# A change to a kernel

A Trainium2 kernel in Tile for eight cores. Each change is traced through the code before it is run; then its result is given, and at the end why.

## The inputs

From the reference program:

~~~python
kernel_name = 'mk_macaron_d1_jaxref_r8_d86179'
~~~

The reference program's inputs, by name, type and shape, before any split over the cores:

~~~text
L0_attn_x: bfloat16 [2, 1024, 128]
L0_attn_W_kv_down: bfloat16 [128, 128]
L0_attn_W_k_up: bfloat16 [128, 128]
L0_attn_W_v_up: bfloat16 [128, 128]
L0_attn_W_q: bfloat16 [128, 128]
L0_attn_W_q_rope: bfloat16 [128, 32]
L0_attn_W_k_rope: bfloat16 [128, 32]
L0_attn_W_o: bfloat16 [128, 128]
L0_ffn_gate_weight: bfloat16 [32, 128]
L0_ffn_gate_up_proj: bfloat16 [32, 192, 128]
L0_ffn_down_proj: bfloat16 [32, 128, 96]
~~~

## The kernel

This version passes the check below. Parts that the changes do not touch are left out, as marked.

~~~python
import numpy as np
import ml_dtypes
import concourse.bass as bass
from concourse import mybir
BF = mybir.dt.bfloat16
F = mybir.dt.float32
I32 = mybir.dt.int32
H = mybir.dt.float16
ACT = mybir.ActivationFunctionType
OP = mybir.AluOpType
AX = mybir.AxisListType
GROUPS = [list(range(8))]
P = 128
SCALE = 1.0 / float(np.sqrt(40.0))
BIG = -30000.0
SAFE = 60.0
# ... lines 17 to 20 left out
def _tables():
# ... lines 22 to 24 left out
    pcf = np.zeros((8, P, 264), np.float32)
    pcb = np.zeros((8, P, P), np.float32)
    il = np.arange(16)
    for c in range(8):
        t = 8 * np.arange(P) + c
        pcf[c, :, 0:128] = 1.0
        for base in (32, 96):
            for half in (0, 16):
                pcf[c, base + half:base + half + 16, 0:128] = cos[t].T
                pcf[c, base + half:base + half + 16, 128:256] = sin[t].T
        pcf[c, :, 256:264] = (np.arange(8) < c).astype(np.float32)[None, :]
# ... lines 36 to 50 left out
    cb[:, 148:276] = np.repeat(cb[:, 128:132], 32, axis=1)
    bf = ml_dtypes.bfloat16
    return pcf, pcb.astype(bf), cb.astype(bf)
class S:
    pass
def ln(nc, wk, x, xn, epst, mhalf):
    st = wk.tile([P, 6], F, name="ln_st")
    mv = wk.tile([P, 2], F, name="ln_mv")
    rs = wk.tile([P, 1], F, name="ln_rs")
    nc.vector.bn_stats(out=st[:], in_=x)
    nc.vector.bn_aggr(out=mv[:], in_=st[:])
    nc.gpsimd.tensor_scalar(out=rs[:], in0=mv[:, 1:2], scalar1=EPS, scalar2=None, op0=OP.add)
    nc.gpsimd.tensor_tensor(out=rs[:], in0=rs[:], in1=mhalf, op=OP.pow)
    nc.vector.tensor_scalar(out=xn, in0=x, scalar1=mv[:, 0:1], scalar2=rs[:], op0=OP.subtract, op1=OP.mult)
def load(tc, s, ins, cp):
    nc = tc.nc
    pcf_h, pcb_h, cb_h = [nc.inline_tensor(a, name=n) for a, n in zip(_tables(), ("t_pcf", "t_pcb", "t_cb"))]
    s.xb = cp.tile([P, 2, P], BF, name="xb")
    s.cb = cp.tile([P, 276], BF, name="cb")
    s.pcf = cp.tile([P, 264], F, name="pcf")
# ... lines 71 to 74 left out
    s.wd = cp.tile([P, P], BF, name="wd")
    s.up = cp.tile([P, 288], BF, name="up")
    s.wq = cp.tile([P, P], BF, name="wq")
    s.wqr = cp.tile([P, 32], BF, name="wqr")
    s.wop = cp.tile([P, 4, P], BF, name="wop")
    gu = ins["L0_ffn_gate_up_proj"]
    for g, eng in enumerate((nc.scalar, nc.sync)):
        eng.dma_start(out=s.wg[:, g, :, :], in_=gu[:, g * 96:(g + 1) * 96, :].rearrange("e (kj s) d -> e kj s d", s=3))
    pid = nc.sync.partition_id()
    nc.sync.dma_start(out=s.xb[:], in_=ins["L0_attn_x"].rearrange("b (i c) d -> i b c d", c=8)[:, :, bass.ds(pid, 1), :])
    s.warm = cp.tile([P, 1], F, name="warm")
    s.cf = cp.tile([P, P], F, name="cf")
    nc.vector.memset(s.warm[:], 0.0)
    nc.scalar.activation(out=s.warm[:], in_=s.warm[:], func=ACT.Silu)
# ... lines 89 to 100 stand in the diff
    nc.gpsimd.memset(s.mhalf[:], -0.5)
    nc.gpsimd.memset(s.cf[:], 1.0)
    nc.gpsimd.affine_select(out=s.cf[:], in_=s.cf[:], pattern=[[-1, P]], base=0, channel_multiplier=1, compare_op=OP.is_equal, fill=0.0)
    s.idt = cp.tile([P, P], BF, name="idt")
    nc.vector.tensor_copy(out=s.idt[:], in_=s.cf[:])
    s.one = cp.tile([P, P], BF, name="one")
    nc.vector.memset(s.one[:], 1.0)
    nc.vector.memset(s.wop[:].rearrange("p a b -> p (a b)").bitcast(F), 0.0)
    s.idb = s.idt[:]
    s.onesb = s.one[:]
    s.ub = s.cb[:, 0:128]
    s.mq = s.cb[:, 128:132]
    s.mrhs = s.cb[:, 132:148]
    s.mqx = s.cb[:, 148:276]
def load_late(tc, ins, s):
    wo = ins["L0_attn_W_o"].rearrange("(g h r) d -> h r g d", h=4, r=8)
    for h in range(4):
        tc.nc.sync.dma_start(out=s.wop[h * 32:h * 32 + 8, :, :], in_=wo[h])
def bcast(tc, dst, src, pat, view=None, stream=None):
    with tc.collective(replica_groups=GROUPS, shared_outs=[dst], sems=1, stream=stream) as cc:
        (recv,) = cc.sems
        n = cc.remote_dma_broadcast_einops(dst if view is None else view, src, remote_sem=recv, repeat=pat)
        cc.wait_inc(recv, n, acquire=[dst])
def route_local(nc, s, wk, ps, xnt32, mask, em, rec):
    pl = ps.tile([P, 32], F, tag="misc", name="pl")
# ... lines 126 to 133 left out
    nc.vector.tensor_tensor(out=mask, in0=rep[:], in1=lg[:], op=OP.not_equal)
# ... lines 135 to 137 left out
    nc.vector.tensor_scalar(out=nm[:], in0=m8[:, 0:1], scalar1=-0.5, scalar2=None, op0=OP.mult)
    nc.scalar.activation(out=th[:], in_=lg[:], func=ACT.Tanh, scale=0.5, bias=nm[:])
    nc.vector.tensor_scalar(out=td[:], in0=th[:], scalar1=-1.0, scalar2=1.0, op0=OP.mult, op1=OP.add)
    nc.vector.reciprocal(out=td[:], in_=td[:])
    nc.vector.scalar_tensor_tensor(out=td[:], in0=th[:], scalar=1.0, in1=td[:], op0=OP.add, op1=OP.mult)
    nc.vector.scalar_tensor_tensor(out=em, in0=td[:], scalar=1.0, in1=mask, op0=OP.mult, op1=OP.mult, accum_out=sm[:])
    nc.vector.reciprocal(out=rec, in_=sm[:])
    nc.vector.tensor_scalar(out=rec, in0=rec, scalar1=0.5, scalar2=None, op0=OP.mult)
def route_global(nc, s, wk, ps, mall, b, em, wexp):
    pp = ps.tile([P, 32], F, tag="misc", name="pp")
    seq = [(s.lm[:, r, :], mall(r, b)) for r in range(8)]
    if b:
        seq += [(s.onesb, mall(r, 0)) for r in range(8)]
    for k, (a, m) in enumerate(seq):
        nc.tensor.matmul(pp[:], lhsT=a, rhs=m, start=(k == 0), stop=(k == len(seq) - 1))
    wkx = wk.tile([P, 32, 4], H, name="wkx")
    nc.vector.scalar_tensor_tensor(out=wkx[:], in0=pp[:, :, None].to_broadcast([P, 32, 4]), scalar=127.5, in1=em[:, :, None].to_broadcast([P, 32, 4]), op0=OP.is_lt, op1=OP.mult)
    pe = ps.tile([P, P], F, tag="misc", name="pe")
    nc.tensor.matmul(pe[:], lhsT=wkx[:].rearrange("p e k -> p (e k)"), rhs=s.idb, start=True, stop=True)
    nc.scalar.copy(out=wexp, in_=pe[:])
def chunk_w(s, gu, j):
    return s.wt[:].rearrange("p r f -> p (r f)")[:, bass.ds(gu * 24 + j, P, step=48)]
def general(tc, s, outs):
    nc = tc.nc
    with tc.sbuf_pool(name="g_c", bufs=1) as gp, tc.sbuf_pool(name="g_w", bufs=2) as wk, tc.psum_pool(name="g_ps", bufs=2) as ps:
        xt = gp.tile([P, 2, P], F, name="g_x")
        nc.vector.tensor_copy(out=xt[:], in_=s.xb[:])
        def lnt(b, xnt, xnt32=None):
            xn = wk.tile([P, P], F, name="g_xn")
            ln(nc, wk, xt[:, b, :], xn[:], None, s.mhalf[:])
            pt = ps.tile([P, P], F, tag="misc", name="g_pt")
            nc.tensor.transpose(pt[:], xn[:], s.cf[:])
            nc.scalar.copy(out=xnt, in_=pt[:])
            if xnt32 is not None:
                nc.vector.tensor_copy(out=xnt32, in_=pt[:])
        def moe():
            mask = gp.tile([P, 2, 32], BF, name="g_mask")
            mall = gp.tile([P, 8, 2, 32], BF, name="g_mall")
            em = gp.tile([P, 2, 32], F, name="g_em")
            rec = gp.tile([P, 2], F, name="g_rec")
            xnt = gp.tile([P, 2, P], H, name="g_xnt")
            for b in range(2):
                x32 = wk.tile([P, P], F, name="g_x32")
                lnt(b, xnt[:, b, :], x32[:])
                route_local(nc, s, wk, ps, x32[:], mask[:, b, :], em[:, b, :], rec[:, b:b + 1])
            bcast(tc, mall[:], mask[:], "R p b e -> S p R b e")
            for b in range(2):
                wexp = wk.tile([P, P], H, name="g_wexp")
                route_global(nc, s, wk, ps, lambda r, bb: mall[:, r, bb, :], b, em[:, b, :], wexp[:])
                hw = wk.tile([P, 24, P], BF, name="g_hw")
                for j in range(24):
                    pgu = ps.tile([P, 2, P], F, tag="misc", name="g_pgu")
# ... lines 190 to 195 left out
                    nc.vector.tensor_mul(hw[:, j, :], h[:], wexp[:])
                po = ps.tile([P, P], F, tag="misc", name="g_po")
                for j in range(24):
                    nc.tensor.matmul(po[:], lhsT=hw[:, j, :], rhs=chunk_d(s, j), start=(j == 0), stop=(j == 23))
                nc.vector.scalar_tensor_tensor(out=xt[:, b, :], in0=po[:], scalar=rec[:, b:b + 1], in1=xt[:, b, :], op0=OP.mult, op1=OP.add)
        def attn():
# ... lines 202 to 204 left out
            nc.vector.reduce_sum(out=cv[:], in_=s.pcf[:, 256:264], axis=AX.X)
            nc.vector.tensor_scalar(out=iv[:], in0=iv[:], scalar1=cv[:], scalar2=-3.0e37, op0=OP.is_gt, op1=OP.mult)
            kl = gp.tile([P, 2, 2, P], H, name="g_kl")
            ql = gp.tile([P, 2, 2, P], H, name="g_ql")
            vl = gp.tile([P, 2, P], H, name="g_vl")
            ka = gp.tile([P, 8, 2, 2, P], H, name="g_ka")
            va = gp.tile([P, 8, 2, P], H, name="g_va")
            for b in range(2):
                xnt = wk.tile([P, P], H, name="g_xa")
                lnt(b, xnt[:])
                for base, dst in ((0, kl), (3, ql)):
                    pk = ps.tile([P, 3, P], F, tag="misc", name="g_pk")
                    for a in range(3):
                        nc.tensor.matmul(pk[:, a, :], lhsT=s.wkq[:, base + a, :], rhs=xnt[:], start=(a == 0), stop=(a == 2), skip_group_check=True)
                    ms = wk.tile([P, P], F, name="g_ms")
                    nk = wk.tile([P, 2, P], F, name="g_nk")
                    nc.vector.tensor_mul(ms[:], pk[:, 2, :], s.pcf[:, 128:256])
                    nc.vector.tensor_mul(nk[:], pk[:, 0:2, :], s.pcf[:, None, 0:128].to_broadcast([P, 2, P]))
                    nc.vector.tensor_add(dst[:, b], nk[:], ms[:, None, :].to_broadcast([P, 2, P]))
                pv = ps.tile([P, P], F, tag="misc", name="g_pv")
                nc.tensor.matmul(pv[:], lhsT=xnt[:], rhs=s.wv[:], start=True, stop=True)
                nc.scalar.copy(out=vl[:, b, :], in_=pv[:])
            bcast(tc, ka[:].rearrange("p r b a t -> p r (b a t)"), kl[:].rearrange("p b a t -> p (b a t)"), "R p f -> S p R f")
            bcast(tc, va[:].rearrange("p r b t -> p r (b t)"), vl[:].rearrange("p b t -> p (b t)"), "R p f -> S p R f")
            for b in range(2):
                at = wk.tile([P, 16, 32], BF, name="g_at")
                nc.vector.memset(at[:], 0.0)
                for h in range(16):
                    g, h4 = h // 4, h % 4
                    a, r0 = g // 2, (g % 2) * 64
                    qh = wk.tile([P, P], H, name="g_qh")
                    nc.vector.tensor_mul(qh[r0:r0 + 64], ql[r0:r0 + 64, b, a, :], s.mq[r0:r0 + 64, h4:h4 + 1].to_broadcast([64, P]))
                    sc = wk.tile([P, 8, P], F, name="g_sc")
                    for c4 in range(2):
                        pq = ps.tile([P, 4, P], F, tag="misc", name="g_pq")
                        nc.tensor.matmul(pq[:], lhsT=qh[r0:r0 + 64], rhs=ka[r0:r0 + 64, c4 * 4:c4 * 4 + 4, b, a, :], start=True, stop=True)
                        nc.vector.tensor_add(sc[:, c4 * 4:c4 * 4 + 4, :], pq[:], iv[:, c4 * 4:c4 * 4 + 4, :])
                    mx = wk.tile([P, 1], F, name="g_mx")
                    nc.vector.tensor_reduce(out=mx[:], in_=sc[:], axis=AX.XY, op=OP.max)
                    nc.vector.tensor_scalar(out=mx[:], in0=mx[:], scalar1=-1.0, scalar2=None, op0=OP.mult)
# ... lines 245 to 247 left out
                    pw = ps.tile([P, 8, P], BF, tag="misc", name="g_pw")
                    for c in range(8):
                        nc.tensor.transpose(pw[:, c, :], w[:, c, :], s.idb)
                    wt = wk.tile([P, 8, P], BF, name="g_wt")
                    nc.vector.tensor_copy(out=wt[:], in_=pw[:])
                    po = ps.tile([P, 8], F, tag="misc", name="g_pav")
# ... lines 254 to 256 left out
                    nc.vector.tensor_scalar(out=at[:, h, 0:8], in0=po[:], scalar1=sm[:], scalar2=None, op0=OP.mult)
                pa = ps.tile([P, 4, P], BF, tag="misc", name="g_pa")
                for g in range(4):
                    nc.tensor.transpose(pa[:, g, :], at[:, 4 * g:4 * g + 4, :].rearrange("p a b -> p (a b)"), s.idb)
                att = wk.tile([P, 4, P], BF, name="g_att")
                nc.vector.tensor_copy(out=att[:], in_=pa[:])
                po2 = ps.tile([P, P], F, tag="misc", name="g_po2")
# ... lines 264 to 269 left out
        for b in range(2):
            fb = wk.tile([P, P], BF, name="g_fb")
            fa = gp.tile([P, 8, P], BF, name=f"g_fa{b}")
            nc.vector.tensor_copy(out=fb[:], in_=xt[:, b, :])
            bcast(tc, fa[:], fb[:], "R p d -> S p R d")
            nc.sync.dma_start(out=outs[0][b].rearrange("(i c) d -> i c d", c=8), in_=fa[:])
def route_local(nc, s, wk, ps, xnt32, mask, em, rec):
    fin = route_mask(nc, s, wk, ps, xnt32, mask)
    fin(em, rec)
def route_mask(nc, s, wk, ps, xnt32, mask):
    pl = ps.tile([P, 32], F, tag="misc", name="pl")
    nc.tensor.matmul(pl[:], lhsT=xnt32, rhs=s.gt[:], start=True, stop=True)
    m8 = wk.tile([P, 8], F, name="m8")
    lg = wk.tile([P, 32], F, name="lg")
    rep = wk.tile([P, 32], F, name="rep")
    nc.vector.max(out=m8[:], in_=pl[:])
    nc.vector.tensor_copy(out=lg[:], in_=pl[:])
    nc.vector.match_replace(out=rep[:], in_to_replace=m8[:], in_values=lg[:], imm_value=-3.0e38)
    nc.vector.tensor_tensor(out=mask, in0=rep[:], in1=lg[:], op=OP.not_equal)
    def fin(em, rec):
        nm = wk.tile([P, 1], F, name="nm")
        th = wk.tile([P, 32], F, name="th")
        td = wk.tile([P, 32], F, name="td")
        sm = wk.tile([P, 1], F, name="sm")
        nc.vector.tensor_scalar(out=nm[:], in0=m8[:, 0:1], scalar1=-0.5, scalar2=None, op0=OP.mult)
        nc.scalar.activation(out=th[:], in_=lg[:], func=ACT.Tanh, scale=0.5, bias=nm[:])
        nc.vector.tensor_scalar(out=td[:], in0=th[:], scalar1=-1.0, scalar2=1.0, op0=OP.mult, op1=OP.add)
        nc.vector.reciprocal(out=td[:], in_=td[:])
        nc.vector.scalar_tensor_tensor(out=td[:], in0=th[:], scalar=1.0, in1=td[:], op0=OP.add, op1=OP.mult)
        nc.vector.scalar_tensor_tensor(out=em, in0=td[:], scalar=1.0, in1=mask, op0=OP.mult, op1=OP.mult, accum_out=sm[:])
        nc.vector.reciprocal(out=rec, in_=sm[:])
    return fin
def route_global(nc, s, wk, ps, mall, b, em, wexp):
    pp = ps.tile([P, 32], F, tag="misc", name="pp")
    ms = wk.tile([P, 8, 32], BF, name="msel")
    nc.vector.tensor_mul(ms[:], mall(slice(0, 8), b), s.ltx[:])
    seq = [(s.ub, mall(r, b)) for r in range(8)]
    if b:
        seq += [(s.onesb, mall(r, 0)) for r in range(8)]
    seq += [(s.idb, ms[:, r, :]) for r in range(8)]
    for k, (a, m) in enumerate(seq):
        nc.tensor.matmul(pp[:], lhsT=a, rhs=m, start=(k == 0), stop=(k == len(seq) - 1))
    wkx = wk.tile([P, 32, 4], H, name="wkx")
    nc.vector.scalar_tensor_tensor(out=wkx[:], in0=pp[:, :, None].to_broadcast([P, 32, 4]), scalar=127.5, in1=em[:, :, None].to_broadcast([P, 32, 4]), op0=OP.is_lt, op1=OP.mult)
    pe = ps.tile([P, P], F, tag="misc", name="pe")
    nc.tensor.matmul(pe[:], lhsT=wkx[:].rearrange("p e k -> p (e k)"), rhs=s.idb, start=True, stop=True)
    nc.scalar.copy(out=wexp, in_=pe[:])
# ... lines 317 to 320 left out
def rope_k(nc, wk, cs, n, m, out):
    ms = wk.tile([P, P], H, name="ms")
    nk = wk.tile([P, 2, P], H, name="nk")
    nc.vector.tensor_mul(ms[:], m, cs[:, 1, :])
    nc.vector.tensor_mul(nk[:], n, cs[:, 0:1, :].to_broadcast([P, 2, P]))
    for a in range(2):
        nc.vector.tensor_add(out(a), nk[:, a, :].rearrange("p (kb il) -> p kb il", il=16), ms[:].rearrange("p (kb il) -> p kb il", il=16))
def rope_q(nc, wk, cs, n, m, out):
    mq = wk.tile([P, P], H, name="mq")
    nq = wk.tile([P, 2, P], H, name="nq")
    nc.vector.tensor_mul(mq[:], m, cs[:, 1, :])
    nc.vector.tensor_mul(nq[:], n, cs[:, 0:1, :].to_broadcast([P, 2, P]))
    nc.vector.tensor_add(out, nq[:], mq[:, None, :].to_broadcast([P, 2, P]))
class Attention:
    def __init__(self, nc, tc, s, cp, wk, ps, cc, b, sems):
        self.nc, self.tc, self.s, self.wk, self.ps, self.cc, self.b = nc, tc, s, wk, ps, cc, b
        self.kl = cp.tile([P, 2, P], H, name=f"kl{b}")
        self.vl = cp.tile([P, P], H, name=f"vl{b}")
        self.ql = cp.tile([P, 2, P], H, name=f"ql{b}")
        self.qblk = cp.tile([P, 2, 4, P], H, name=f"qblk{b}")
        self.kall = [cp.tile([P, 8, P], H, name=f"kall{b}{a}") for a in range(2)]
# ... lines 342 to 349 stand in the diff
        for a in range(2):
            for kbs in ((0,), (1, 7), (2, 6), (3, 5)):
                self.tiles.append([(kb, a) for kb in kbs])
        self.tiles.append([(4, 0), (4, 1)])
        self.av = None
        self.live = {}
    def dsts(self):
        return [t[:] for t in (*self.kall, self.vall, self.sall)]
    def kview(self, a):
        return self.kl[:, a, :].rearrange("p (il kb) -> p kb il", kb=8)
    def send_k(self, a):
        gather(self.cc, self.sems[a], self.kall[a][:], self.kl[:, a, :], "R p f -> S p R f")
# ... lines 362 to 378 stand in the diff
                                      self.s.mqx.rearrange("p (h t) -> p h t", t=32)[:, :, None, :].to_broadcast([P, 4, 4, 32]))
# ... lines 380 to 386 stand in the diff
    def scores(self, n):
        nc, s = self.nc, self.s
        sc = self.ps.tile([P, 2, 512], F, tag="sc", name="sc", bufs=2)
        wt = self.wk.tile([P, 2, 512], BF, name="wt", bufs=3)
        lay, off = [], 0
        for kb, a in self.tiles[n]:
            nq = P - 16 * kb
            lay.append((kb, a, off, nq))
            off += 4 * nq
        for k, (kb, a, off, nq) in enumerate(lay):
            for gp in range(2):
                r = slice(64 * gp, 64 * gp + 64)
                o = sc[:, gp, off:off + 4 * nq].rearrange("p (h q) -> p h q", h=4)
                nc.tensor.matmul(o, lhsT=self.kall[a][:].rearrange("p r f -> p (r f)")[r, bass.ds(kb, P, step=8)], rhs=self.qblk[r, a, :, 16 * kb:P], start=(k == 0), stop=False, skip_group_check=True, tile_position=(64 * gp, 0))
        for k, (kb, a, off, nq) in enumerate(lay):
            for gp in range(2):
                r = slice(64 * gp, 64 * gp + 64)
                o = sc[:, gp, off:off + 4 * nq].rearrange("p (h q) -> p h q", h=4)
                nc.tensor.matmul(o[:, :, 0:16], lhsT=s.pcb[r, :], rhs=s.mrhs[r, None, :].to_broadcast([64, 4, 16]), start=False, stop=(k == len(lay) - 1), skip_group_check=True, tile_position=(64 * gp, 0))
        nc.scalar.activation(out=wt[:], in_=sc[:], func=ACT.Exp, scale=self.sct[:])
        self.live[n] = (wt, lay)
    def values(self, n):
        nc = self.nc
        wt, lay = self.live.pop(n)
        if self.av is None:
            self.av = self.ps.tile([P, 4, P], F, tag="av", name=f"av{self.b}", bufs=2)
        for k, (kb, a, off, nq) in enumerate(lay):
            for gp in range(2):
                g = 2 * a + gp
                for h in range(4):
                    nc.tensor.matmul(self.av[32 * h:32 * h + 32, g, 16 * kb:P], lhsT=self.vaug[:, kb, 4 * g + h, :], rhs=wt[:, gp, off + h * nq:off + (h + 1) * nq],
                                     start=(n == 0 and k == 0 and gp == 0), stop=(n == len(self.tiles) - 1 and k == len(lay) - 1 and gp == 1), skip_group_check=True, tile_position=(0, 32 * h))
    def finish(self, xin, xout):
        nc, s, wk = self.nc, self.s, self.wk
        t1 = wk.tile([P, 16, 32], F, name="t1")
        nc.vector.transpose(out=t1[:].rearrange("p a b -> p (a b)"), in_=self.av[:].rearrange("p a b -> p (a b)"))
        rc = wk.tile([P, 16], F, name="rc")
        nc.vector.reciprocal(out=rc[:], in_=t1[:, :, 8])
        nc.vector.tensor_mul(s.apad[:, :, 0:8], t1[:, :, 0:8], rc[:, :, None].to_broadcast([P, 16, 8]))
        at = wk.tile([P, 512], H, name="at")
        nc.vector.transpose(out=at[:], in_=s.apad[:].rearrange("p a b -> p (a b)"))
        po = self.ps.tile([P, P], F, tag="misc", name="pwo")
        for g in range(4):
            nc.tensor.matmul(po[:], lhsT=at[:, g * P:(g + 1) * P], rhs=s.wop[:, g, :], start=(g == 0), stop=(g == 3))
        nc.vector.tensor_add(xout, po[:], xin)
class Moe:
    def __init__(self, nc, s, cp, wk, ps, tag):
        self.nc, self.s, self.wk, self.ps = nc, s, wk, ps
        self.h = cp.tile([P, 24, P], H, name="h" + tag)
        self.hw = cp.tile([P, 24, P], H, name="hw" + tag)
        self.wexp = cp.tile([P, P], H, name="wexp" + tag)
        self.em = cp.tile([P, 32], F, name="em" + tag)
        self.rec = cp.tile([P, 1], F, name="rec" + tag)
        self.tag = tag
    def hidden(self, q, xnt, act=False):
        nc = self.nc
        pg = self.ps.tile([P, 2, 4, P], F, tag="sc", name="sc_gu", bufs=2)
        for gu in range(2):
            for j in range(4):
                nc.tensor.matmul(pg[:, gu, j, :], lhsT=chunk_w(self.s, gu, 4 * q + j), rhs=xnt, start=(j == 0), stop=(j == 3), skip_group_check=True)
        if act:
            sg = self.wk.tile([P, 4, P], H, name="sgh")
            uu = self.wk.tile([P, 4, P], H, name="uuh")
            nc.scalar.activation(out=sg[:], in_=pg[:, 0], func=ACT.Silu)
            nc.scalar.copy(out=uu[:], in_=pg[:, 1])
            nc.vector.tensor_mul(self.h[:, 4 * q:4 * q + 4, :], uu[:], sg[:])
        else:
            sg = self.wk.tile([P, 4, P], F, name="sg")
            nc.scalar.activation(out=sg[:], in_=pg[:, 0], func=ACT.Silu)
            nc.vector.tensor_mul(self.h[:, 4 * q:4 * q + 4, :], pg[:, 1], sg[:])
    def weigh(self, q, pool=False):
        (self.nc.gpsimd if pool else self.nc.vector).tensor_mul(self.hw[:, 4 * q:4 * q + 4, :], self.h[:, 4 * q:4 * q + 4, :], self.wexp[:, None, :].to_broadcast([P, 4, P]))
    def down(self, q):
        if q == 0:
            self.po = self.ps.tile([P, P], F, tag="misc", name="po")
        for j in range(4 * q, 4 * q + 4):
            self.nc.tensor.matmul(self.po[:], lhsT=self.hw[:, j, :], rhs=chunk_d(self.s, j), start=(j == 0), stop=(j == 23))
    def add(self, xin, xout):
        self.nc.vector.scalar_tensor_tensor(out=xout, in0=self.po[:], scalar=self.rec[:], in1=xin, op0=OP.mult, op1=OP.add)
def gather(cc, sem, dst, src, pat, view=None):
    n = cc.remote_dma_broadcast_einops(dst if view is None else view, src, remote_sem=sem, repeat=pat)
    cc.wait_inc(sem, n, acquire=[dst])
def fast(tc, s, ins, outs, cp, wk, ps):
    nc = tc.nc
    s.apad = cp.tile([P, 16, 32], H, name="apad")
    x1 = cp.tile([P, P], F, name="x1")
    x2 = cp.tile([P, P], F, name="x2")
    fb = [cp.tile([P, P], BF, name=f"fb{b}") for b in range(2)]
    fa = [cp.tile([P, 8, P], BF, name=f"fa{b}") for b in range(2)]
    s.wt = [cp.tile([P, 8, 256], BF, name=f"wt{k}") for k in range(3)]
    wtl = cp.tile([P, 3, 16, 2, 8], BF, name="wtl")
    s.dt = cp.tile([P, 24, P], BF, name="dt")
    dtp = cp.tile([P, 3, P], BF, name="dtp")
    s.gt = cp.tile([P, 32], F, name="gt")
# ... lines 481 to 488 stand in the diff
    def stats(x, tag):
        st = wk.tile([P, 6], F, name="ln_st")
        mv = cp.tile([P, 2], F, name="mv_" + tag)
        nc.vector.bn_stats(out=st[:], in_=x)
        nc.vector.bn_aggr(out=mv[:], in_=st[:])
        return mv
    def rstd(mv, tag):
        rs = cp.tile([P, 1], F, name="rs_" + tag)
        nc.gpsimd.tensor_scalar(out=rs[:], in0=mv[:, 1:2], scalar1=EPS, scalar2=None, op0=OP.add)
        nc.gpsimd.tensor_tensor(out=rs[:], in0=rs[:], in1=s.mhalf[:], op=OP.pow)
        return rs
    def norm(x, mv, rs):
        xn = wk.tile([P, P], F, name="xn")
        nc.vector.tensor_scalar(out=xn[:], in0=x, scalar1=mv[:, 0:1], scalar2=rs[:], op0=OP.subtract, op1=OP.mult)
        return xn
    def flip(xn):
        pt = ps.tile([P, P], F, tag="misc", name="ptx")
        nc.tensor.transpose(pt[:], xn[:], s.cf[:])
        return pt
    def f16(pt, tag, copy):
        xnt = cp.tile([P, P], H, name="xnt_" + tag)
        copy(out=xnt[:], in_=pt[:])
        return xnt
    def f32(pt, tag):
        x32 = cp.tile([P, P], F, name="x32_" + tag)
        nc.vector.tensor_copy(out=x32[:], in_=pt[:])
        return x32
    def emit(b, sem):
        gather(cc, sem, fa[b][:], fb[b][:], "R p d -> S p R d")
        nc.sync.dma_start(out=outs[0][b].rearrange("(i c) d -> i c d", c=8), in_=fa[b][:])
    a1 = Attention(nc, tc, s, cp, wk, ps, None, 1, None)
    a0 = Attention(nc, tc, s, cp, wk, ps, None, 0, None)
    shared = [t[:] for t in (*s.wt, s.dt, *mall, *fa)] + a1.dsts() + a0.dsts()
    dtl = nc.dram_tensor("down_t", [P, 3, P], BF)
    with tc.collective(replica_groups=GROUPS, shared_outs=shared, sems=16) as cc, tc.manual_schedule():
        S = list(cc.sems)
        a1.cc = a0.cc = cc
        a1.sems, a0.sems = S[8:12], S[12:16]
        load(tc, s, ins, cp)
# ... lines 528 to 534 stand in the diff
            for g in range(2):
# ... lines 536 to 549 stand in the diff
        pd = ps.tile([P, 3, P], BF, tag="misc", name="pd")
# ... lines 551 to 589 stand in the diff
            for a in range(3):
                nc.tensor.matmul(pk[:, a, :], lhsT=s.wkq[:, a, :], rhs=xnt, start=(a == 0), stop=False, skip_group_check=True)
            nc.tensor.matmul(pk[:, 3, :], lhsT=xnt, rhs=s.wv[:], start=False, stop=True, skip_group_check=True)
            return pk
        def queries(xnt):
            pq = ps.tile([P, 3, P], F, tag="misc", name="pq")
# ... lines 596 to 681 stand in the diff
        wsq = cp.tile([P, 2], F, name="wsq")
        ones32 = cp.tile([P, P], F, name="ones32")
# ... lines 684 to 736 stand in the diff
        m3.weigh(5)
        m3.down(4)
# ... lines 739 to 744 stand in the diff
    with tc.sbuf_pool(name="cp", bufs=1) as cp:
        with tc.sbuf_pool(name="wk", bufs=2) as wk, tc.psum_pool(name="ps", bufs=2) as ps:
            s = S()
            fine = fast(tc, s, ins, outs, cp, wk, ps)
        flag = nc.values_load(fine[0:1, 0:1], min_val=0, max_val=1)
        with tc.If(flag < 1):
            general(tc, s, outs)
~~~

## The check

Each version is built for the chip and then run in the instruction-level simulator with its race detector on. The run must end, and the outputs must be finite and agree with the reference within bounds. A version can fail by a data race, a semaphore race, a deadlock, NaN or inf, wrong values, a read of memory that it has not written, or a refusal by the build. The simulator fills memory that was never written with NaN and refuses most reads of bytes that still belong to an earlier tile. Tile gives a tile its slot at its first write; tiles of one tag take their slots in the order in which the code first writes them, while other ready work may be reordered; a deadlock over slots is found when the kernel is built.

## Change 1, to the kernel above

~~~diff
--- before.py
+++ after.py
@@ -89,12 +89,12 @@
     nc.scalar.dma_start(out=s.gw[:], in_=ins["L0_ffn_gate_weight"][:, :])
     nc.scalar.dma_start(out=s.dn[:], in_=ins["L0_ffn_down_proj"].rearrange("e d f -> d e f"))
     nc.scalar.dma_start(out=s.cb[:], in_=cb_h[:, :])
+    nc.scalar.dma_start(out=s.wq[:], in_=ins["L0_attn_W_q"][:, :])
     nc.sync.dma_start(out=s.pcf[:], in_=pcf_h[bass.ds(pid, 1), :, :].rearrange("o p w -> (o p) w"))
     nc.sync.dma_start(out=s.wd[:], in_=ins["L0_attn_W_kv_down"][:, :])
     nc.sync.dma_start(out=s.up[:, 0:128], in_=ins["L0_attn_W_k_up"][:, :])
     nc.sync.dma_start(out=s.up[:, 128:256], in_=ins["L0_attn_W_v_up"][:, :])
     nc.sync.dma_start(out=s.up[:, 256:288], in_=ins["L0_attn_W_k_rope"][:, :])
-    nc.sync.dma_start(out=s.wq[:], in_=ins["L0_attn_W_q"][:, :])
     nc.sync.dma_start(out=s.wqr[:], in_=ins["L0_attn_W_q_rope"][:, :])
     nc.sync.dma_start(out=s.pcb[:], in_=pcb_h[bass.ds(pid, 1), :, :].rearrange("o p w -> (o p) w"))
     s.mhalf = cp.tile([P, 1], F, name="mhalf")
@@ -342,8 +342,9 @@
         self.vall = cp.tile([P, 8, P], H, name=f"vall{b}")
         self.vaug = cp.tile([P, 8, 16, 32], H, name=f"vaug{b}")
         self.st = cp.tile([P, 4], F, name=f"st{b}")
-        self.sall = cp.tile([P, 8, 4], F, name=f"sall{b}")
-        self.smx = cp.tile([P, 4], F, name=f"smx{b}")
+        self.ns = 3 if b else 1
+        self.sall = cp.tile([P, 8, self.ns], F, name=f"sall{b}")
+        self.smx = cp.tile([P, self.ns], F, name=f"smx{b}")
         self.sct = cp.tile([P, 1], F, name=f"sct{b}")
         self.sems = sems
         self.tiles = []
@@ -362,17 +363,19 @@
     def send_v(self):
         gather(self.cc, self.sems[2], self.vall[:], self.vl[:].rearrange_multi_partition("(kb il) d -> kb il d", il=16), "R kb il d -> S R il kb d",
                view=self.vall[:].rearrange_multi_partition("(r il) kb d -> r il kb d", il=16))
-    def square(self, k):
-        if k == 0:
-            self.sq = self.wk.tile([P, 4, P], BF, name="sq")
+    def norms(self, k, eng):
+        nc = self.nc
         src = (self.kl, self.ql)[k]
-        self.nc.gpsimd.tensor_mul(self.sq[:, 2 * k:2 * k + 2, :], src[:], src[:])
-    def norms(self):
-        self.pn = self.ps.tile([P, 4, P], F, tag="misc", name="pn")
-        self.nc.tensor.matmul(self.pn[:], lhsT=self.s.onesb, rhs=self.sq[:], start=True, stop=True)
+        sq = self.wk.tile([P, 2, P], BF, name="sq")
+        eng.tensor_mul(sq[:], src[:], src[:])
+        pn = self.ps.tile([P, 2, P], F, tag="misc", name="pn")
+        nc.tensor.matmul(pn[:], lhsT=self.s.onesb, rhs=sq[:], start=True, stop=True)
+        return pn
+    def largest(self, k, pn):
+        k = self.ns if k else 0
+        self.nc.vector.tensor_reduce(out=self.st[:, k:k + 1], in_=pn[:], axis=AX.XY, op=OP.max)
     def send_stats(self):
-        self.nc.vector.tensor_reduce(out=self.st[:, 0:2], in_=self.pn[:].rearrange("p (k a) t -> p k a t", k=2), axis=AX.XY, op=OP.max)
-        gather(self.cc, self.sems[3], self.sall[:], self.st[:], "R p f -> S p R f")
+        gather(self.cc, self.sems[3], self.sall[:], self.st[:, 0:self.ns], "R p f -> S p R f")
     def spread_q(self):
         for a in range(2):
             self.nc.vector.tensor_mul(self.qblk[:, a].rearrange("p h (x t) -> p h x t", t=32), self.ql[:, a, :].rearrange("p (x t) -> p x t", t=32)[:, None].to_broadcast([P, 4, 4, 32]),
@@ -380,7 +383,7 @@
     def bound(self):
         nc = self.nc
         nc.vector.tensor_reduce(out=self.smx[:], in_=self.sall[:].rearrange("p r f -> p f r"), axis=AX.X, op=OP.max)
-        nc.vector.tensor_scalar(out=self.sct[:], in0=self.smx[:, 0:1], scalar1=self.smx[:, 1:2], scalar2=SAFE * SAFE, op0=OP.mult, op1=OP.is_le)
+        nc.vector.tensor_scalar(out=self.sct[:], in0=self.smx[:, 0:1], scalar1=self.st[:, self.ns:self.ns + 1], scalar2=SAFE * SAFE, op0=OP.mult, op1=OP.is_le)
     def fill_v(self):
         for half in range(2):
             self.nc.gpsimd.tensor_copy(out=self.vaug[:, 4 * half:4 * half + 4, :, 0:8], in_=self.vall[:, 4 * half:4 * half + 4, :].rearrange("p k (h r) -> p k h r", r=8))
@@ -481,8 +484,8 @@
     s.ltx = cp.tile([P, 8, 32], BF, name="ltx")
     s.wkq = cp.tile([P, 6, P], H, name="wkq")
     s.wv = cp.tile([P, P], H, name="wv")
-    mask = [cp.tile([P, 32], BF, name=f"mask{k}") for k in range(2)]
-    mall = [cp.tile([P, 8, 32], BF, name=f"mall{k}") for k in range(2)]
+    mask = [cp.tile([P, 32 + k], BF, name=f"mask{k}") for k in range(2)]
+    mall = [cp.tile([P, 8, 32 + k], BF, name=f"mall{k}") for k in range(2)]
     m1, m3 = (Moe(nc, s, cp, wk, ps, k) for k in "13")
     at = {}
     ones = float(np.array([0x3C003C00], np.uint32).view(np.float32)[0])
@@ -528,7 +531,6 @@
         nc.vector.memset(s.apad[:].rearrange("p a b -> p (a b)").bitcast(F), 0.0)
         nc.vector.memset(s.wkq[:, 2, :], 0.0)
         nc.vector.memset(s.wkq[:, 5, :], 0.0)
-        nc.vector.memset(a0.st[:, 2:4], 0.0)
         nc.gpsimd.memset(a1.vaug[:].rearrange("p a b c -> p (a b c)").bitcast(F), ones)
         def wflip(k, copy):
             pw = ps.tile([P, 2, 16, 8], BF, tag="misc", name="pw")
@@ -536,14 +538,21 @@
                 nc.tensor.transpose(pw[:, g, :, :].rearrange("p a b -> p (a b)"), s.wg[:, g, k, :], s.idb)
             copy(out=wtl[:, k].rearrange("p e g j -> p g e j"), in_=pw[:])
             gather(cc, S[k], s.wt[k][:], wtl[:, k].rearrange("p e g j -> p (e g j)"), "R p f -> S p R f")
+        dw = ps.tile([P, 4, P], F, tag="av", name="dw", bufs=2)
+        def keep_warm(n):
+            for k in range(n):
+                nc.tensor.matmul(dw[:, 0, :], lhsT=s.idb, rhs=s.idb, start=True, stop=True)
+        keep_warm(9)
         wflip(0, nc.vector.tensor_copy)
         mva = stats(s.xb[:, 0, :], "a")
         rsa = rstd(mva, "a")
         wflip(1, nc.scalar.copy)
+        keep_warm(4)
         wflip(2, nc.scalar.copy)
         pg = ps.tile([P, 32], BF, tag="misc", name="pg")
         nc.tensor.transpose(pg[:], s.gw[:], s.idb[0:32, 0:32])
         nc.scalar.copy(out=s.gt[:], in_=pg[:])
+        keep_warm(6)
         mvc = stats(s.xb[:, 1, :], "c")
         rsc = rstd(mvc, "c")
         dnv = s.dn[:].rearrange("p e f -> p (e f)")
@@ -551,39 +560,43 @@
         for k in range(3):
             nc.tensor.transpose(pd[:, k, :], dnv[:, bass.ds(k, P, step=3)], s.idb)
         nc.scalar.mul(out=dtp[:], in_=pd[:], mul=0.5)
+        keep_warm(3)
         wdt = cp.tile([P, P], BF, name="wdt")
         pw = ps.tile([P, P], BF, tag="misc", name="pwd")
         nc.tensor.transpose(pw[:], s.wd[:], s.idb)
         nc.scalar.copy(out=wdt[:], in_=pw[:])
+        keep_warm(8)
         xa = norm(s.xb[:, 0, :], mva, rsa)
         pt = flip(xa)
         xnta = f16(pt, "a", nc.scalar.copy)
-        x32a = f32(pt, "a")
+        x32a = f32(flip(xa), "a")
         xc = norm(s.xb[:, 1, :], mvc, rsc)
+        nc.vector.tensor_reduce(out=a1.st[:, 1:3], in_=wtl[:].rearrange("p s e g j -> p g (s e) j"), axis=AX.XY, op=OP.max, apply_absolute_value=True)
         nc.sync.dma_start(out=dtl[:, :, :], in_=dtp[:])
         load_late(tc, ins, s)
+        nc.gpsimd.tensor_copy(out=s.ltx[:], in_=s.pcf[:, 256:264, None].to_broadcast([P, 8, 32]))
+        cs = s.pcf[:, 0:256].rearrange("p (k t) -> p k t", k=2)
+        cs16 = cp.tile([P, 2, P], H, name="cs16")
+        nc.gpsimd.tensor_copy(out=cs16[:], in_=cs)
+        kv = s.wkq[:].rearrange("p a (c r) -> p a c r", r=64)
+        nc.gpsimd.tensor_scalar(out=kv[:, 3:5, :, 0:32], in0=s.wq[:].rearrange("p (a c r) -> p a c r", a=2, c=2), scalar1=SCALE, scalar2=None, op0=OP.mult)
         fin1 = route_mask(nc, s, wk, ps, x32a[:], mask[0][:])
+        gather(cc, S[4], mall[0][:], mask[0][:], "R p e -> S p R e")
         m1.hidden(0, xnta[:])
-        nc.gpsimd.tensor_copy(out=s.ltx[:], in_=s.pcf[:, 256:264, None].to_broadcast([P, 8, 32]))
-        gather(cc, S[4], mall[0][:], mask[0][:], "R p e -> S p R e")
         pc = flip(xc)
         xntc = f16(pc, "c", nc.scalar.copy)
         pf = ps.tile([P, 288], F, tag="misc", name="pf")
         nc.tensor.matmul(pf[:], lhsT=wdt[:], rhs=s.up[:], start=True, stop=True)
-        kv = s.wkq[:].rearrange("p a (c r) -> p a c r", r=64)
-        nc.gpsimd.tensor_scalar(out=kv[:, 3:5, :, 0:32], in0=s.wq[:].rearrange("p (a c r) -> p a c r", a=2, c=2), scalar1=SCALE, scalar2=None, op0=OP.mult)
         for a in range(2):
             nc.gpsimd.tensor_scalar(out=kv[:, 3 + a, :, 32:64], in0=s.wqr[:, None, :].to_broadcast([P, 2, 32]), scalar1=SCALE, scalar2=None, op0=OP.mult)
         nc.gpsimd.tensor_scalar(out=kv[:, 5, :, 32:48], in0=s.wqr[:, None, 16:32].to_broadcast([P, 2, 16]), scalar1=-SCALE, scalar2=None, op0=OP.mult)
         nc.gpsimd.tensor_scalar(out=kv[:, 5, :, 48:64], in0=s.wqr[:, None, 0:16].to_broadcast([P, 2, 16]), scalar1=SCALE, scalar2=None, op0=OP.mult)
-        cs = s.pcf[:, 0:256].rearrange("p (k t) -> p k t", k=2)
-        cs16 = cp.tile([P, 2, P], H, name="cs16")
-        nc.gpsimd.tensor_copy(out=cs16[:], in_=cs)
+        m1.hidden(1, xnta[:])
         nc.scalar.copy(out=kv[:, 0:2, :, 0:32], in_=pf[:, 0:128].rearrange("p (a c r) -> p a c r", a=2, c=2))
         nc.scalar.copy(out=kv[:, 0:2, :, 32:64], in_=pf[:, None, None, 256:288].to_broadcast([P, 2, 2, 32]))
-        nc.vector.tensor_scalar(out=kv[:, 2, :, 32:48], in0=pf[:, None, 272:288].to_broadcast([P, 2, 16]), scalar1=-1.0, scalar2=None, op0=OP.mult)
-        nc.vector.tensor_copy(out=kv[:, 2, :, 48:64], in_=pf[:, None, 256:272].to_broadcast([P, 2, 16]))
-        nc.vector.tensor_copy(out=s.wv[:], in_=pf[:, 128:256])
+        nc.scalar.mul(out=kv[:, 2, :, 32:48], in_=pf[:, None, 272:288].to_broadcast([P, 2, 16]), mul=-1.0)
+        nc.scalar.copy(out=kv[:, 2, :, 48:64], in_=pf[:, None, 256:272].to_broadcast([P, 2, 16]))
+        nc.scalar.copy(out=s.wv[:], in_=pf[:, 128:256])
         fin1(m1.em[:], m1.rec[:])
         def keys(xnt):
             pk = ps.tile([P, 4, P], F, tag="misc", name="pk")
@@ -596,86 +609,81 @@
             for a in range(3):
                 nc.tensor.matmul(pq[:, a, :], lhsT=s.wkq[:, 3 + a, :], rhs=xnt, start=(a == 0), stop=(a == 2), skip_group_check=True)
             return pq
-        m1.hidden(1, xnta[:])
+        m1.hidden(2, xnta[:], act=True)
         pk = keys(xntc[:])
         pk16 = cp.tile([P, 3, P], H, name="pk16")
         nc.scalar.copy(out=pk16[:], in_=pk[:, 0:3, :])
         nc.scalar.copy(out=a1.vl[:], in_=pk[:, 3, :])
-        pq = queries(xntc[:])
-        pq16 = cp.tile([P, 3, P], H, name="pq16")
-        nc.scalar.copy(out=pq16[:], in_=pq[:])
+        m1.hidden(3, xnta[:])
         rope_k(nc, wk, cs16, pk16[:, 0:2, :], pk16[:, 2, :], a1.kview)
         gather(cc, S[3], s.dt[:], dtl[:, :, :].rearrange("(q j) k d -> q (j k) d", j=8), "R q a d -> S R q a d", view=s.dt[:].rearrange_multi_partition("(r q) a d -> r q a d", q=16))
         a1.send_k(0)
         a1.send_k(1)
         a1.send_v()
-        a1.square(0)
-        m1.hidden(2, xnta[:], act=True)
-        rope_q(nc, wk, cs16, pq16[:, 0:2, :], pq16[:, 2, :], a1.ql[:])
-        a1.square(1)
-        nc.vector.tensor_reduce(out=a1.st[:, 2:4], in_=wtl[:].rearrange("p s e g j -> p g (s e) j"), axis=AX.XY, op=OP.max, apply_absolute_value=True)
-        m1.hidden(3, xnta[:])
-        a1.norms()
-        a1.send_stats()
+        pq = queries(xntc[:])
+        pq16 = cp.tile([P, 3, P], H, name="pq16")
+        nc.scalar.copy(out=pq16[:], in_=pq[:])
         route_global(nc, s, wk, ps, lambda r, _: mall[0][:, r, :], 0, m1.em[:], m1.wexp[:])
         m1.hidden(4, xnta[:], act=True)
+        pn = a1.norms(0, nc.gpsimd)
         m1.weigh(0)
         m1.weigh(1, pool=True)
         m1.hidden(5, xnta[:])
         nc.scalar.activation(out=s.warm[:], in_=s.warm[:], func=ACT.Exp)
-        a1.spread_q()
         m1.weigh(2)
         m1.weigh(3, pool=True)
+        a1.largest(0, pn)
+        a1.send_stats()
         m1.weigh(4)
         m1.weigh(5)
+        for q in range(6):
+            m1.down(q)
+        rope_q(nc, wk, cs16, pq16[:, 0:2, :], pq16[:, 2, :], a1.ql[:])
+        pn = a1.norms(1, nc.vector)
+        a1.fill_v()
+        a1.spread_q()
+        a1.scores(0)
+        a1.largest(1, pn)
         a1.bound()
-        for q in range(4):
-            m1.down(q)
-        a1.scores(0)
-        m1.down(4)
-        m1.down(5)
+        m1.add(s.xb[:, 0, :], x1[:])
         a1.scores(1)
-        a1.fill_v()
-        m1.add(s.xb[:, 0, :], x1[:])
         mvd = stats(x1[:], "d")
         rsd = rstd(mvd, "d")
         nc.gpsimd.memset(a0.vaug[:].rearrange("p a b c -> p (a b c)").bitcast(F), ones)
         a1.values(0)
-        a1.scores(2)
         xd = norm(x1[:], mvd, rsd)
         pt = flip(xd)
         xntd = f16(pt, "d", nc.vector.tensor_copy)
-        a1.values(1)
+        a1.scores(2)
         pk = keys(xntd[:])
         pq = queries(xntd[:])
-        nc.scalar.copy(out=a0.vl[:], in_=pk[:, 3, :])
+        a1.values(1)
         a1.scores(3)
         rope_k(nc, wk, cs, pk[:, 0:2, :], pk[:, 2, :], a0.kview)
-        a0.send_v()
         a0.send_k(0)
         a0.send_k(1)
-        a0.square(0)
+        pn = a0.norms(0, nc.vector)
+        nc.scalar.copy(out=a0.vl[:], in_=pk[:, 3, :])
+        a0.largest(0, pn)
+        a0.send_stats()
+        a0.send_v()
+        rope_q(nc, wk, cs, pq[:, 0:2, :], pq[:, 2, :], a0.ql[:])
         a1.values(2)
-        rope_q(nc, wk, cs, pq[:, 0:2, :], pq[:, 2, :], a0.ql[:])
-        nc.vector.tensor_mul(a0.sq[:, 2:4, :], a0.ql[:], a0.ql[:])
-        a0.norms()
         a1.scores(4)
-        a0.send_stats()
+        pn = a0.norms(1, nc.vector)
         a0.spread_q()
+        a0.largest(1, pn)
+        a0.bound()
+        nc.vector.tensor_copy(out=mask[1][:, 32:33], in_=a0.sct[:])
         a0.fill_v()
         a1.values(3)
         a1.scores(5)
         a1.values(4)
         a1.scores(6)
         a1.values(5)
-        a1.scores(7)
+        a0.scores(0)
         a1.values(6)
-        a1.scores(8)
-        a0.bound()
-        a0.scores(0)
-        a1.values(7)
         a0.scores(1)
-        a1.values(8)
         mn = cp.tile([P, 4], F, name="mn")
         fine0 = cp.tile([P, 1], F, name="fine0")
         fine = cp.tile([P, 1], I32, name="fine")
@@ -684,53 +692,51 @@
         def filled(k):
             pc = ps.tile([P, 32], F, tag="misc", name="pc")
             for r in range(8):
-                nc.tensor.matmul(pc[:], lhsT=s.onesb, rhs=mall[k][:, r, :], start=(r == 0), stop=(r == 7))
+                nc.tensor.matmul(pc[:], lhsT=s.onesb, rhs=mall[k][:, r, 0:32], start=(r == 0), stop=(r == 7))
             nc.vector.tensor_reduce(out=mn[:, k:k + 1], in_=pc[:], axis=AX.X, op=OP.min)
         nc.gpsimd.memset(ones32[:], 1.0)
         for n in range(9):
             a0.values(n)
             if n < 7:
                 a0.scores(n + 2)
-            if n == 1:
-                a1.finish(s.xb[:, 1, :], fb[1][:])
-                emit(1, S[7])
+            else:
+                a1.scores(n)
             if n == 3:
                 filled(0)
-                nc.vector.tensor_mul(wsq[:], a1.smx[:, 2:4], a1.smx[:, 2:4])
+                nc.vector.tensor_mul(wsq[:], a1.smx[:, 1:3], a1.smx[:, 1:3])
             if n == 5:
                 pw2 = ps.tile([P, 2], F, tag="misc", name="pw2")
                 nc.tensor.matmul(pw2[:], lhsT=ones32[:], rhs=wsq[:], start=True, stop=True)
                 nc.vector.tensor_copy(out=wsq[:], in_=pw2[:])
-                nc.vector.tensor_mul(mn[:, 2:3], a0.sct[:], a1.sct[:])
                 nc.vector.tensor_scalar(out=mn[:, 3:4], in0=wsq[:, 0:1], scalar1=wsq[:, 1:2], scalar2=(60000.0 / 128.0) ** 2, op0=OP.mult, op1=OP.is_le)
-                nc.vector.tensor_mul(mn[:, 2:3], mn[:, 2:3], mn[:, 3:4])
-                nc.vector.scalar_tensor_tensor(out=fine0[:], in0=mn[:, 0:1], scalar=127.5, in1=mn[:, 2:3], op0=OP.is_ge, op1=OP.mult)
+                nc.vector.scalar_tensor_tensor(out=fine0[:], in0=mn[:, 0:1], scalar=127.5, in1=mn[:, 3:4], op0=OP.is_ge, op1=OP.mult)
+                nc.vector.tensor_mul(mask[1][:, 32:33], a0.sct[:], a1.sct[:])
+        a0.finish(x1[:], x2[:])
         nc.scalar.activation(out=s.warm[:], in_=s.warm[:], func=ACT.Silu)
-        a0.finish(x1[:], x2[:])
         mve = stats(x2[:], "e")
         rse = rstd(mve, "e")
+        a1.values(7)
+        a1.values(8)
         xe = norm(x2[:], mve, rse)
         pt = flip(xe)
         xnte = f16(pt, "e", nc.scalar.copy)
-        x32e = f32(pt, "e")
-        fin3 = route_mask(nc, s, wk, ps, x32e[:], mask[1][:])
+        x32e = f32(flip(xe), "e")
+        fin3 = route_mask(nc, s, wk, ps, x32e[:], mask[1][:, 0:32])
         gather(cc, S[5], mall[1][:], mask[1][:], "R p e -> S p R e")
         m3.hidden(0, xnte[:])
         m3.hidden(1, xnte[:], act=True)
         fin3(m3.em[:], m3.rec[:])
+        route_global(nc, s, wk, ps, lambda r, _: mall[1][:, r, 0:32], 0, m3.em[:], m3.wexp[:])
         m3.hidden(2, xnte[:])
-        route_global(nc, s, wk, ps, lambda r, _: mall[1][:, r, :], 0, m3.em[:], m3.wexp[:])
+        m3.weigh(0)
         m3.hidden(3, xnte[:], act=True)
-        m3.weigh(0)
         m3.weigh(1, pool=True)
-        filled(1)
         m3.weigh(2)
         m3.hidden(4, xnte[:], act=True)
         m3.down(0)
         m3.down(1)
         m3.down(2)
         m3.weigh(3)
-        nc.vector.tensor_scalar(out=fine[:], in0=mn[:, 1:2], scalar1=127.5, scalar2=fine0[:], op0=OP.is_ge, op1=OP.mult)
         m3.hidden(5, xnte[:])
         m3.down(3)
         m3.weigh(4)
@@ -739,6 +745,12 @@
         m3.down(5)
         m3.add(x2[:], fb[0][:])
         emit(0, S[6])
+        a1.finish(s.xb[:, 1, :], fb[1][:])
+        emit(1, S[7])
+        filled(1)
+        nc.vector.tensor_reduce(out=mn[:, 2:3], in_=mall[1][:, :, 32:33], axis=AX.XY, op=OP.min)
+        nc.vector.tensor_mul(mn[:, 2:3], mn[:, 2:3], fine0[:])
+        nc.vector.tensor_scalar(out=fine[:], in0=mn[:, 1:2], scalar1=127.5, scalar2=mn[:, 2:3], op0=OP.is_ge, op1=OP.mult)
     return fine
 def kernel(tc, ins, outs):
     nc = tc.nc
~~~

### Trace

1. Hunks in order, no judgement.
 - `load`: the `s.wq` DMA moves from the sync queue to the scalar queue.
 - `__init__`: `sall` and `smx` shrink from 4 columns to `ns` (3 for b=1, 1 for b=0); `st` stays [P,4].
 - `square`/`norms` become `norms(k, eng)` and `largest(k, pn)`; tags "sq" (bufs 2) and "misc" (bufs 2). `send_stats` sends `st[:, 0:ns]`; `bound` takes the q norm from `st[:, ns]`.
 - `fast`: `mask[1]` and `mall[1]` grow to 33 columns; the memset of `a0.st[:, 2:4]` goes.
 - `dw`, tag "av", with `keep_warm` matmuls; a second `flip` for `x32a` and `x32e`; weight preparation is moved, and three copies go from VectorE to ScalarE.
 - Batch 1: `queries`, `norms`, `down`, `rope_q`, `fill_v`, `scores`, `bound`, `add` are reordered.
 - Batch 0: `vl`, `send_v`, `norms`, `bound` are reordered; a1 tiles 7 and 8 move into the a0 loop; `a1.finish`, `emit(1)`, `filled(1)` and the final flag move to the end.

2. The `s.wq` DMA. Its reader is `kv[:, 3:5, :, 0:32]` on GpSimd, still written after `load`; the tile dependency carries the completion wait. `kv` and `cs16` are now defined above their first use. Closed.

3. Stats columns. For a1, `largest(0)` writes column 0, the moved `tensor_reduce` writes `a1.st[:, 1:3]`, and `largest(1)` writes column 3. The gather sends 0:3, so all sent bytes are written. For a0, columns 0 and 1 are used and only 0 is sent. The removed memset therefore leaves no unwritten byte that is read or sent, and `wsq` correctly follows to `a1.smx[:, 1:3]`.

4. Is the local q maximum consistent across cores? `sct` may now differ per core. `mask[1][:, 32:33]` receives `a0.sct * a1.sct` at n == 5, is gathered by S[5], and the `min` over `mall[1][:, :, 32:33]` makes the flag common again. `mall[1]` rows are 66 bytes, so bf16 starts at 66r bytes are multiples of 2, the element alignment that the Trainium skill's SBUF page asks for. `route_global` and `filled` both slice 0:32.

5. PSUM tag "av", two slots. `dw` takes one, `a1.av` the other, and `a0.av` at `a0.values(0)` takes `dw`'s after its last `keep_warm(8)`. `a1.av` is held to `a1.finish` at the end. No fourth tile is asked for. Banks: misc 2, sc 2×2, av 2, eight in all. `keep_warm` reads only `s.idb`, written in `load`.

6. PSUM tag "misc" in batch 0: `pk` and `pq` are live when `a0.norms(0, nc.vector)` wants a slot for `pn`. Does this cycle? `pk`'s last reader is `nc.scalar.copy(out=a0.vl[:], in_=pk[:, 3, :])`, written after `pn`'s matmul. That copy needs only `pk` and earlier ACT work (`a1.scores(3)`), none of which depends on `pn`. TensorE waits while ScalarE advances, so no cycle appears from the printed lines. `pn` for norms(1) comes after `largest(0, pn)` and `rope_q`, which free a slot.

7. "misc" in batch 1: `po` is taken at `m1.down(0)` and freed at `m1.add`; `pn` for `norms(1)` takes the other slot, freed by `largest(1)`. Two live, which fits.

8. The `wt` tiles, bufs 3. Before the loop `a1.scores` runs 0..6 and `a0.scores` 0, 1. In the loop n=0 issues a0 tile 2, n=3 tile 5, n=6 tile 8; n=7 and n=8 issue a1 tiles 7 and 8. At the loop's end live holds a1's 7 and 8, popped by `a1.values(7)` and `a1.values(8)`. All nine tiles of each batch are scored and consumed, never more than three at once.

9. Order of `bound` against `scores`, batch 0. `scores` ends in `nc.scalar.activation(out=wt[:], in_=sc[:], func=ACT.Exp, scale=self.sct[:])`, so `sct` must be written first. `a0.bound()` comes after `a0.largest(1, pn)` and ahead of `a0.scores(0)`. Good.

10. The same for batch 1. The old order was `a1.bound()`, then the downs, then `a1.scores(0)`. The new lines are `a1.spread_q()`, `a1.scores(0)`, `a1.largest(1, pn)`, `a1.bound()`. Who writes `a1.sct` before the Exp of tile 0? Its tile call is in `__init__`, which writes nothing. The only printed write is in `bound`: `nc.vector.tensor_scalar(out=self.sct[:], ...)`. The memsets in `fast` cover `apad`, `wkq` and `vaug`, not `sct`.
 Left-out lines 71 to 74 lie in `load`, which receives no Attention object; lines 317 to 320 lie between functions. Neither can name `a1.sct`.

11. Can Tile repair this? Dependencies follow the order in which instructions are traced: the Exp reads `sct`, then `bound` writes it, a write after a read. Tile would hold `bound` behind the Exp, not the reverse. At the Exp of `a1.scores(0)` the [P,1] scale operand has no earlier write, and the tile would not yet even have received its slot. `a1.scores(1)` onward read the value properly; tile 0 does not.

12. Remaining places. `a0.finish` and `a1.finish` share `s.apad` in program order, and its zero columns 8:32 come from the initial memset. `mn` column 2 is written by the final `tensor_reduce` before `tensor_mul` reads it. Each collective semaphore is still used for one gather: S[0..7], a1 8..11, a0 12..15. Nothing else opens a fault.

13. Weighing: the read of `a1.sct` ahead of its only writer is certain on every schedule and sits in straight-line code. NaN in the weights of tile 0, and from there in the outputs, would be only its consequence. The forecast is a read of never-written memory, met at the Exp of `a1.scores(0)`.

Verdict before the run: it reads memory that it has not written, or goes out of bounds (chance of passing: 3 in 100).

### Result

The version read memory that it had not written, or went out of bounds.

~~~text
concourse.bass_interp.WorkerFailure: Worker process crashed during simulation: 4 (exit code 1), 5 (exit code 1), 6 (exit code 1), 7 (exit code 1), 8 (exit code 1)
Worker 4 raised RuntimeError: Attempt to read data for sbuf tensor sct1_145 (id: 48) accessed memory that's uninitialized
(The other workers' errors are in this exception's `raised`, and on stderr.)
~~~

## Trying a fix

Steps 10 and 11 found this: `sct1_145` in the message is the tile `sct1`, `a1.sct`, read by the Exp of `a1.scores(0)`. A repair has to put `a1.largest(1, pn)` and `a1.bound()` ahead of it; every other printed `scores` call already follows its bound.

~~~diff
--- before.py
+++ after.py
@@ -643,7 +643,7 @@
         a1.fill_v()
         a1.spread_q()
-        a1.scores(0)
         a1.largest(1, pn)
         a1.bound()
+        a1.scores(0)
         m1.add(s.xb[:, 0, :], x1[:])
         a1.scores(1)
~~~

`bound` now writes `a1.sct` before the Exp of tile 0 reads it, and its own inputs, column 3 of `a1.st` and the gathered `sall`, are written or announced earlier. No tile is added; `pn` is freed no later. The wait on the gathered statistics cannot cycle, since every core sends them before it. What remains is a second fault in the reordered batches or the final flag, which the early stop would have hidden. Chance of passing: 87 in 100.

The patched version passed the check.

The run confirms that with `a1.largest(1, pn)` and `a1.bound()` above `a1.scores(0)` the version passes, the reordered batches and the final flag included; the patched version was not run on a chip. The patch cures the fault by order alone. It gives up only the written place of `a1.scores(0)` ahead of those two calls. No run tested the other hunks singly, and the code shows no other place to mend.

## Why change 1 failed

The rule comes from the code's order and the message: a per-partition scale must be written by an earlier traced instruction. In the kernel before the change, `a1.bound()` stood ahead of `a1.scores(0)`.

A chip would be harmed (not run): ScalarE computes `func(scale * in + bias)`, as the Trainium skill's ScalarE page says, so leftover bytes would scale every score of tile 0. `bound` would then write a proper `sct`, so the flag need not send the kernel to `general`.

The trace in hindsight. The forecast before the first run was right, by the true cause. Step 10 decided it by asking who writes `a1.sct`; step 11 added that trace order cannot repair it.

Step 10 has false words beside the point: "then the downs, then `a1.scores(0)`". Only four of the six, `for q in range(4)`, came first; `m1.down(4)` and `m1.down(5)` followed. Its memset list for `fast` also omits `ones32`. Step 1's "three copies" are two copies and one multiplication by -1.0.

Step 11's remark that the tile would have no slot was beside the point: the build went through and the message reports uninitialized memory. Step 10 dismissed left-out lines by their place, which the message bears out.

The patched version keeps the slot tags, column counts and `mall[1]` layout of steps 3 to 8, so those doubts are settled as far as the check, build and simulator, goes.

To carry over. When a call is moved up within a straight-line schedule, list every operand it reads, scalar operands such as an activation's `scale` included, and find the write of each above the new position, because Tile orders accesses as they are traced.
